# Late expert tiles: earlier first transpose on the tensor engine, swapped turn banks, and routing-table arithmetic spread between the statistics on the vector engine

A Trainium2 kernel in raw Bass, reviewed for correctness before it was run.

## The reference

~~~python
import numpy as np
import jax
import jax.numpy as jnp
def _softmax(x, axis=-1):
    return jax.nn.softmax(x, axis=axis)
def _gelu(x):
    return jax.nn.gelu(x, approximate=True)
def _silu(x):
    return jax.nn.silu(x)
def _sigmoid(x):
    return jax.nn.sigmoid(x)
def _layernorm(x, axis=-1, eps=1e-05):
    m = jnp.mean(x, axis=axis, keepdims=True)
    v = jnp.var(x, axis=axis, keepdims=True)
    return (x - m) / jnp.sqrt(v + eps)
def _scatter_add(tgt, idx, src, axis=0):
    return tgt.at[idx].add(src)
def _segment_sum(src, seg, n):
    return jax.ops.segment_sum(src, seg, n)
kernel_name = 'mk_decoder_postln_d1_seqx_r4_cb35d7'
def setup_inputs(seed: int=0):
    np.random.seed(seed)
    _w = jnp.asarray
    def _rec_inputs():
        import jax
        import jax.numpy as jnp
        _rk = jax.random.key(seed)
        x = -9.806e-05 + 1 * jax.random.normal(jax.random.fold_in(_rk, 1), (4, 1024, 256), jnp.float32)
        _lenS = 1024 - jax.random.randint(jax.random.fold_in(_rk, 7), (4,), 0, max(1, 1024 // 4) + 1, jnp.int32)
        _lenS2 = 64 - jax.random.randint(jax.random.fold_in(_rk, 8), (4,), 0, max(1, 64 // 4) + 1, jnp.int32)
        _ctx_1024P = jax.random.normal(jax.random.fold_in(_rk, 11), (4, 16, 256), jnp.float32)
        _ctx_1024c = jax.random.dirichlet(jax.random.fold_in(_rk, 511), 0.3 * jnp.ones((16,), jnp.float32), (4, 64))
        _ctx_1024t = jnp.einsum('bsk,bkd->bsd', _ctx_1024c, _ctx_1024P)
        _ctx_1024t = _ctx_1024t * jax.lax.rsqrt(jnp.mean(jnp.square(_ctx_1024t)) + 1e-12) * 0.953939
        ctx_1024 = -1.52775e-05 + 0.999936 * (_ctx_1024t + 0.3 * jax.random.normal(jax.random.fold_in(_rk, 611), (4, 64, 256), jnp.float32))
        return (x, ctx_1024)
    x, ctx_1024 = _rec_inputs()
    def _L0_attn_setup():
        import jax, jax.numpy as jnp
        import numpy as np
        LN_EPS = 1e-05
        def _forward(x, W_in, conv_w, conv_b, a_param, W_out, ln_w, ln_b):
            B, T, D = x.shape
            K = conv_w.shape[-1]
            proj = jnp.einsum('btd,ed->bte', x, W_in)
            gate, val = (proj[..., :D], proj[..., D:])
            g = jax.nn.sigmoid(gate)
            v = jax.lax.conv_general_dilated(val.transpose(0, 2, 1), conv_w, window_strides=(1,), padding=[(K // 2, K // 2)], feature_group_count=D, dimension_numbers=('NCH', 'OIH', 'NCH'))
            v = (v + conv_b[None, :, None]).transpose(0, 2, 1)
            a = jnp.tanh(a_param)
            gv = g * v
            def step(h, u):
                h = a * h + u
                return (h, h)
            h0 = jnp.zeros((B, D), dtype=x.dtype)
            _, y = jax.lax.scan(step, h0, gv.transpose(1, 0, 2))
            y = y.transpose(1, 0, 2)
            res = x + jnp.einsum('btd,ed->bte', y, W_out)
            mu = jnp.mean(res, axis=-1, keepdims=True)
            var = jnp.mean(jnp.square(res - mu), axis=-1, keepdims=True)
            return (res - mu) * jax.lax.rsqrt(var + LN_EPS) * ln_w + ln_b
        key = jax.random.key(seed)
        ks = jax.random.split(key, 6)
        B, T, D, K = (8, 512, 256, 5)
        x = jax.random.normal(ks[0], (B, T, D), dtype=jnp.float32)
        W_in = jax.random.normal(ks[1], (2 * D, D), dtype=jnp.float32) * (1.0 / np.sqrt(D))
        conv_w = jax.random.normal(ks[2], (D, 1, K), dtype=jnp.float32) * (1.0 / np.sqrt(K))
        conv_b = jax.random.normal(ks[3], (D,), dtype=jnp.float32) * 0.1
        a_param = jax.random.normal(ks[4], (D,), dtype=jnp.float32)
        W_out = jax.random.normal(ks[5], (D, D), dtype=jnp.float32) * (1.0 / np.sqrt(D))
        ln_w = jnp.ones((D,), dtype=jnp.float32)
        ln_b = jnp.zeros((D,), dtype=jnp.float32)
        return {'x': x, 'W_in': W_in, 'conv_w': conv_w, 'conv_b': conv_b, 'a_param': a_param, 'W_out': W_out, 'ln_w': ln_w, 'ln_b': ln_b}
    _L0_attn_all = _L0_attn_setup()
    _L0_attn_in = {k: v for k, v in _L0_attn_all.items() if k in ('W_in', 'conv_w', 'conv_b', 'a_param', 'W_out', 'ln_w', 'ln_b')}
    del _L0_attn_all
    def _L0_xattn_setup():
        import jax, jax.numpy as jnp
        import numpy as np
        D = 256
        NUM_ITERS = 3
        EPS = 1e-06
        SCALE = D ** (-0.5)
        def rmsnorm(x, w, eps=EPS):
            return x * jax.lax.rsqrt(jnp.mean(x * x, axis=-1, keepdims=True) + eps) * w
        def gru_cell(x, h, wih, whh, bih, bhh):
            gx = x @ wih.T + bih
            gh = h @ whh.T + bhh
            xr, xz, xn = jnp.split(gx, 3, axis=-1)
            hr, hz, hn = jnp.split(gh, 3, axis=-1)
            r = jax.nn.sigmoid(xr + hr)
            z = jax.nn.sigmoid(xz + hz)
            n = jnp.tanh(xn + r * hn)
            return (1.0 - z) * n + z * h
        key = jax.random.key(seed)
        ks = jax.random.split(key, 8)
        B, K, M, d = (8, 64, 1024, D)
        w_std = d ** (-0.5)
        return {'slots': jax.random.normal(ks[0], (B, K, d), jnp.float32), 'P': jax.random.normal(ks[1], (B, M, d), jnp.float32), 'Wq': jax.random.normal(ks[2], (d, d), jnp.float32) * w_std, 'Wk': jax.random.normal(ks[3], (d, d), jnp.float32) * w_std, 'Wv': jax.random.normal(ks[4], (d, d), jnp.float32) * w_std, 'gru_wih': jax.random.normal(ks[5], (3 * d, d), jnp.float32) * w_std, 'gru_whh': jax.random.normal(ks[6], (3 * d, d), jnp.float32) * w_std, 'gru_bih': jnp.zeros((3 * d,), jnp.float32), 'gru_bhh': jnp.zeros((3 * d,), jnp.float32), 'slot_norm_w': jnp.ones((d,), jnp.float32), 'input_norm_w': jnp.ones((d,), jnp.float32)}
    _L0_xattn_all = _L0_xattn_setup()
    _L0_xattn_in = {k: v for k, v in _L0_xattn_all.items() if k in ('Wq', 'Wk', 'Wv', 'gru_wih', 'gru_whh', 'gru_bih', 'gru_bhh', 'slot_norm_w', 'input_norm_w')}
    del _L0_xattn_all
    def _L0_ffn_setup():
        import jax, jax.numpy as jnp
        import numpy as np
        B, S, H, E = (2, 2048, 256, 8)
        SCALE = 0.5
        key = jax.random.key(seed)
        k1, k2 = jax.random.split(key)
        x = jax.random.normal(k1, (B, S, H), dtype=jnp.float32)
        gate_w = jax.random.normal(k2, (E, H), dtype=jnp.float32) * 0.02
        coeff = SCALE * (1.0 + 0.05 * jnp.arange(E, dtype=jnp.float32))
        expert_w = coeff[:, None, None] * jnp.eye(H, dtype=jnp.float32)
        return {'x': x, 'gate_w': gate_w, 'expert_w': expert_w}
    _L0_ffn_all = _L0_ffn_setup()
    _L0_ffn_in = {k: v for k, v in _L0_ffn_all.items() if k in ('gate_w', 'expert_w')}
    del _L0_ffn_all
    return {'x': x, 'ctx_1024': ctx_1024, 'L0_attn_W_in': _L0_attn_in['W_in'], 'L0_attn_conv_w': _L0_attn_in['conv_w'], 'L0_attn_conv_b': _L0_attn_in['conv_b'], 'L0_attn_a_param': _L0_attn_in['a_param'], 'L0_attn_W_out': _L0_attn_in['W_out'], 'L0_attn_ln_w': _L0_attn_in['ln_w'], 'L0_attn_ln_b': _L0_attn_in['ln_b'], 'L0_xattn_Wq': _L0_xattn_in['Wq'], 'L0_xattn_Wk': _L0_xattn_in['Wk'], 'L0_xattn_Wv': _L0_xattn_in['Wv'], 'L0_xattn_gru_wih': _L0_xattn_in['gru_wih'], 'L0_xattn_gru_whh': _L0_xattn_in['gru_whh'], 'L0_xattn_gru_bih': _L0_xattn_in['gru_bih'], 'L0_xattn_gru_bhh': _L0_xattn_in['gru_bhh'], 'L0_xattn_slot_norm_w': _L0_xattn_in['slot_norm_w'], 'L0_xattn_input_norm_w': _L0_xattn_in['input_norm_w'], 'L0_ffn_gate_w': _L0_ffn_in['gate_w'], 'L0_ffn_expert_w': _L0_ffn_in['expert_w']}
def reference(x, ctx_1024, L0_attn_W_in, L0_attn_conv_w, L0_attn_conv_b, L0_attn_a_param, L0_attn_W_out, L0_attn_ln_w, L0_attn_ln_b, L0_xattn_Wq, L0_xattn_Wk, L0_xattn_Wv, L0_xattn_gru_wih, L0_xattn_gru_whh, L0_xattn_gru_bih, L0_xattn_gru_bhh, L0_xattn_slot_norm_w, L0_xattn_input_norm_w, L0_ffn_gate_w, L0_ffn_expert_w):
    import jax
    import jax.numpy as jnp
    def _L0_attn_ref(x, W_in, conv_w, conv_b, a_param, W_out, ln_w, ln_b):
        import jax, jax.numpy as jnp
        import numpy as np
        LN_EPS = 1e-05
        def _forward(x, W_in, conv_w, conv_b, a_param, W_out, ln_w, ln_b):
            B, T, D = x.shape
            K = conv_w.shape[-1]
            proj = jnp.einsum('btd,ed->bte', x, W_in)
            gate, val = (proj[..., :D], proj[..., D:])
            g = jax.nn.sigmoid(gate)
            v = jax.lax.conv_general_dilated(val.transpose(0, 2, 1), conv_w, window_strides=(1,), padding=[(K // 2, K // 2)], feature_group_count=D, dimension_numbers=('NCH', 'OIH', 'NCH'))
            v = (v + conv_b[None, :, None]).transpose(0, 2, 1)
            a = jnp.tanh(a_param)
            gv = g * v
            def step(h, u):
                h = a * h + u
                return (h, h)
            h0 = jnp.zeros((B, D), dtype=x.dtype)
            _, y = jax.lax.scan(step, h0, gv.transpose(1, 0, 2))
            y = y.transpose(1, 0, 2)
            res = x + jnp.einsum('btd,ed->bte', y, W_out)
            mu = jnp.mean(res, axis=-1, keepdims=True)
            var = jnp.mean(jnp.square(res - mu), axis=-1, keepdims=True)
            return (res - mu) * jax.lax.rsqrt(var + LN_EPS) * ln_w + ln_b
        return _forward(x, W_in, conv_w, conv_b, a_param, W_out, ln_w, ln_b)
    def _L0_xattn_ref(slots, P, Wq, Wk, Wv, gru_wih, gru_whh, gru_bih, gru_bhh, slot_norm_w, input_norm_w):
        import jax, jax.numpy as jnp
        import numpy as np
        D = 256
        NUM_ITERS = 3
        EPS = 1e-06
        SCALE = D ** (-0.5)
        def rmsnorm(x, w, eps=EPS):
            return x * jax.lax.rsqrt(jnp.mean(x * x, axis=-1, keepdims=True) + eps) * w
        def gru_cell(x, h, wih, whh, bih, bhh):
            gx = x @ wih.T + bih
            gh = h @ whh.T + bhh
            xr, xz, xn = jnp.split(gx, 3, axis=-1)
            hr, hz, hn = jnp.split(gh, 3, axis=-1)
            r = jax.nn.sigmoid(xr + hr)
            z = jax.nn.sigmoid(xz + hz)
            n = jnp.tanh(xn + r * hn)
            return (1.0 - z) * n + z * h
        Pn = rmsnorm(P, input_norm_w)
        k_proj = Pn @ Wk.T
        v_proj = Pn @ Wv.T
        for _ in range(NUM_ITERS):
            sn = rmsnorm(slots, slot_norm_w)
            q_proj = sn @ Wq.T
            scores = jnp.einsum('bkd,bmd->bkm', q_proj, k_proj) * SCALE
            attn = jax.nn.softmax(scores, axis=-2)
            attn = attn / (jnp.sum(attn, axis=-1, keepdims=True) + EPS)
            updates = jnp.einsum('bkm,bmd->bkd', attn, v_proj)
            slots = gru_cell(updates, slots, gru_wih, gru_whh, gru_bih, gru_bhh)
        return slots
    def _L0_ffn_ref(x, gate_w, expert_w):
        import jax, jax.numpy as jnp
        import numpy as np
        B, S, H, E = (2, 2048, 256, 8)
        SCALE = 0.5
        scores = jnp.einsum('bsh,eh->bse', x, gate_w)
        chosen = jnp.argmax(scores, axis=-1)
        onehot = jax.nn.one_hot(chosen, gate_w.shape[0], dtype=x.dtype)
        expert_out = jnp.einsum('bsh,efh->bsef', x, expert_w)
        return x + jnp.einsum('bsef,bse->bsf', expert_out, onehot)
    x = _layernorm(x + _L0_attn_ref(x, L0_attn_W_in, L0_attn_conv_w, L0_attn_conv_b, L0_attn_a_param, L0_attn_W_out, L0_attn_ln_w, L0_attn_ln_b), axis=-1)
    x = _layernorm(x + _L0_xattn_ref(x, ctx_1024, L0_xattn_Wq, L0_xattn_Wk, L0_xattn_Wv, L0_xattn_gru_wih, L0_xattn_gru_whh, L0_xattn_gru_bih, L0_xattn_gru_bhh, L0_xattn_slot_norm_w, L0_xattn_input_norm_w), axis=-1)
    x = _layernorm(x + _L0_ffn_ref(x, L0_ffn_gate_w, L0_ffn_expert_w), axis=-1)
    return x
_drawn_inputs = setup_inputs
def setup_inputs(seed=0):
    import zlib
    import numpy as np
    out = dict(_drawn_inputs(seed))
    spreads = {'L0_attn_ln_w': (1.0, 0.2),
     'L0_attn_ln_b': (0.0, 0.1),
     'L0_xattn_gru_bih': (0.0, 0.1),
     'L0_xattn_gru_bhh': (0.0, 0.1),
     'L0_xattn_slot_norm_w': (1.0, 0.6),
     'L0_xattn_input_norm_w': (1.0, 0.2)}
    factors = {'L0_ffn_gate_w': 8.0}
    for name, (base, spread) in spreads.items():
        noise = np.random.default_rng([zlib.crc32(name.encode()), seed]).standard_normal(out[name].shape)
        drawn = base * np.exp(spread * noise) if base else spread * noise
        out[name] = jnp.asarray(drawn.astype(out[name].dtype))
    for name, factor in factors.items():
        out[name] = (out[name] * factor).astype(out[name].dtype)
    return out
~~~

## The kernel before

This version passed the check below.

Parts that the change does not touch are left out, as marked.

~~~python
from contextlib import ExitStack
import concourse.bass as bass
from concourse import mybir
ALU = mybir.AluOpType
ACT = mybir.ActivationFunctionType
F32 = mybir.dt.float32
F32R = mybir.dt.float32r
I32 = mybir.dt.int32
AX_X = mybir.AxisListType.X
P = 128
BANK = 512
EPS_LN = 1e-5
EPS_RMS = 1e-6
EPS_ATTN = 1e-6
B = 4
ITERS = 3
RSQRT_SEED = 0x5F3759DF
PASSES = ((0, 0), (1, 0), (0, 1))
def decoder_layer(nc, x, xT, ctxT, vecs, w_inT, w_outT, wq, wkT, wvT, wihT, whhT, gateT, expertT,
                  lnw, lnb, ident_in, order_in, out, x1_dram):
    TOK, D = x.shape
    M = ctxT.shape[1] // B
    T = TOK // B
    C = D // P
    J = T // BANK
    TJ = BANK // P
    NT = T // P
    G3 = wihT.shape[1]
    E = gateT.shape[1]
    K = 5
    HALO = K // 2
    V_CB, V_A, V_SN, V_IN, V_BIH, V_BHH = K, K + 1, K + 2, K + 3, K + 4, K + 7
    NV = K + 10
    STEPS = ITERS * B
    U = J * C
    SCALE = float(D) ** -0.5
    ROW = D + 2
    REGION = P + TOK
    NS = E + 1
    CW = P + NS
    NTL = TOK // P + E - 1
    TG = 3
    NG = NTL // TG
    SKIP = 65536
# ... lines 45 to 50 left out
    rows = nc.dram_tensor("sorted_rows", (E * REGION + P, ROW), F32, kind="Internal").ap()
    ew_dram = nc.dram_tensor("expert_plus", (D, E * D), F32, kind="Internal").ap()
# ... lines 53 to 58 left out
    with root:
        def space(stack, side=None):
            def sb(name, shape, dt=F32):
                return stack.enter_context(nc.sbuf_tensor(name, shape, dt, side=side))
            return sb
        def sem(name):
            return root.enter_context(nc.semaphore(name))
        sb = space(root)
        psum = root.enter_context(nc.psum_tensor("psum", [P, 8, BANK], F32))
# ... lines 68 to 96 left out
        RSQRT_OPS = 12
# ... lines 98 to 182 left out
        i_col = sb4("i_col", [P, 1])
        i_tile = sb4("i_tile", [P, NTL])
        region = sb4("region", [P, E + 1])
        reset8 = sb4("reset8", [P, E, NT + 1])
# ... lines 187 to 192 left out
        R_B, Z_B, HN_B, XN_B, S_B = 0, 2, 4, 5, 6
        PAIRS = ITERS * 2
        QU = 2 * U
        NB = 2 * J
        LAST = PAIRS - 1
        UL = QU * LAST
        ew = full[:, :, 0:2, :].rearrange("p c b t -> p c (b t)")
        GROUPS = ((0, NT), (NT, NT), (2 * NT, NT), (3 * NT, TJ), (3 * NT + TJ, TJ))
        NGRP = len(GROUPS)
        BANK_OF = (6, 7, 6, 7, 6, 7, 6, 7, 6, 7, 6, 6, 7, 6, 7, 6, 7, 6, 7, 7, 6, 7, 6, 7, 7, 6, 7, 6, 7, 6, 4, 5)
        BEFORE = (None, None, 0, 1, 2, 3, 4, 5, 6, 7, 8, 10, None, 11, 12, 13, 14, 15, 16, 18, None, 19, 20, 21,
                  23, None, 24, 25, 26, 27, None, None)
        DEST_BEFORE = {12: 1, 20: 3, 25: 5}
        RANK_B = (7, 6, 6, 0, 0)
        RANK_AFTER = (9, 17, 22, None, 30)
        SOON = 3
        NSOON = 5 * TG
        NE = NSOON // TG
        NLAST = NTL - NSOON
        corner = ssq[:, 0:C * E].rearrange("p (c e) -> p c e", c=C)
        def hot(g):
            return hot8[g % 2] if g < 3 else hot4[g % 2]
        def cum(g):
            return cum8[g % 2] if g < 3 else cum4[g % 2]
        def rank_rows(g):
            n = GROUPS[g][1]
            return psum[:, RANK_B[g], 0:E * n].rearrange("p (e t) -> p e t", e=E)
        def counts(g):
            return psum[:, RANK_B[g], E * NT:E * NT + E]
        def row_slot(n):
            return n % (3 * NT)
        def table(r, w):
            return gru[:, r, 0:w]
        cnt, tiles_e, ends, firsts, left = (table(2, 5 * E)[:, i * E:(i + 1) * E] for i in range(5))
        bounds = gru[:, 3, 0:2 * (E + 1)].rearrange("p (a e) -> p a e", a=2)
        rises = gru[:, 4, 0:2 * E].rearrange("p (a e) -> p a e", a=2)
        passed = gru[:, 0, 0:NLAST * E].rearrange("p (i e) -> p i e", e=E)
        climbs = gru[:, 1, 0:2 * NLAST * E].rearrange("p (a i e) -> p a i e", a=2, e=E)
        t_two = gru[:, 5, 0:2 * NLAST].rearrange("p (a i) -> p a i", a=2)
        t_exp, t_row, t_min, t_cnt = (gru[:, 6, i * NLAST:(i + 1) * NLAST] for i in range(4))
        t_base, t_off, t_dup = (gru[:, 7, i * NLAST:(i + 1) * NLAST].bitcast(I32) for i in range(3))
        def part(p):
            if p < NG - 1:
                return p % 2, slice(0, TG)
            return (NG - 1) % 2, slice(0, TG - 1) if p == NG - 1 else slice(TG - 1, TG)
        def turned(i):
            return psum[:, 1 if i < NSOON else i % 2, 0:D]
        def expert_out(i):
            return psum[:, 2 + i % 6, 0:D]
        def X(u):
            return gru[:, u % 3, :]
        def Z(u):
            return gru[:, 3 + u % 3, :]
        def DF(u):
            return gru[:, 6 + u % 2, :]
        def blk(j):
            return slice(j * BANK, (j + 1) * BANK)
        def seq(k, h):
            return 2 * (k % 2) + h
        def place(q):
            return q // U, (q // C) % J, q % C
        def block_of(i):
            return i // J, blk(i % J)
        def pair_banks(t):
            return t[:].rearrange("p (j n) -> p j n", j=J)
        tmp.close()
        p1 = ExitStack()
        sb1 = space(p1)
        wi = sb1("w_in", [P, C, 2 * D])
        xt = sb1("x_tm", [P, NT, D])
        wo = sb1("w_out", [P, C, D])
        lw = sb1("ln_w", [P, D])
        lb = sb1("ln_b", [P, D])
        sb1("res_place", [P, 6 * NT])
        res = sb1("res", [P, 2, NT, D])
        gates = sb1("gates", [P, 2, C, T])
        st6 = sb1("st6", [P, NT, 6])
        mvs = sb1("mvs", [P, 2, NT, 2])
        rss = sb1("rss", [P, 2, NT])
        nms = sb1("nms", [P, 2, NT])
        acol = sb1("acol", [P, C])
        rrs = sb1("rrs", [P, B, NT])
        ring = ExitStack()
        sbg = space(ring, "right")
# ... lines 277 to 282 left out
        nm3 = sbg("nm3", [P, 2, TG])
        oidx = sbg("out_index", [P, 4, TG], I32)
        a_cnt, a_full, a_ends, a_first, a_from, a_rise = (
            sbg(f"soon_{name}", [P, E]) for name in ("cnt", "full", "ends", "first", "from", "rise"))
        a_passed = sbg("soon_passed", [P, NSOON, E])
        a_exp, a_row = sbg("soon_exp", [P, NSOON]), sbg("soon_row", [P, NSOON])
        a_base, a_off = sbg("soon_base", [P, NSOON], I32), sbg("soon_off", [P, NSOON], I32)
        ring.close()
        p2 = ExitStack()
# ... lines 292 to 300 left out
        HG = G3 // 2
        BM = B * M
        CT = C * T
        H_AT, L_AT = 2 * CT, 2 * CT
# ... lines 305 to 321 left out
        GB, VB, OB = 0, 2, 4
        TBS = (6, 7, 0, 1)
        TAPS = K - 1
        H2 = NT // 2
        WINDOWS = ((0, 1, 1, 0), (0, 2, 2, 1), (1, 2, 0, 2), (0, 1, 3, 0), (1, 2, 0, 3), (0, 1, 4, 0), (1, 2, 0, 4))
        FIRST = (0, 1, 3, 5)
        SECOND = (1, 2, 4, 6)
        def turn_bank(i):
            return TBS[i % 4] if i < 2 * H2 else TBS[i % 2]
        def value_bank(i):
            return TBS[i % 2] if i < B else VB + i % 2
        def half(h):
            return slice(h * M, (h + 1) * M)
# ... lines 335 to 338 left out
        with nc.Block(no_gpsimd_drain=True) as block:
            @block.sync
            def _(sp):
# ... lines 342 to 414 left out
                def row_of(i):
                    at = a_base[0:1, i:i + 1] if i < NSOON else t_base[0:1, i - NSOON:i - NSOON + 1]
                    return sp.value_load(at)
                def gather(i, at_row, signal):
# ... lines 419 to 421 left out
                for g in range(SOON):
                    sp.wait_ge(row_out[g], 16 * GROUPS[g][1])
                for i in range(NSOON):
                    if i >= 4 * TG and i % TG == 0:
                        sp.wait_ge(turn_mm, i - 3 * TG)
                        sp.wait_ge(idx_done, i // TG - 3)
                    gather(i, places[i] if i < TG else row_of(i), gat_in[i // TG % 4])
                sp.wait_ge(base_set, 2)
                places = [row_of(NSOON + i) for i in range(TG)]
                for g in range(SOON, NGRP):
                    sp.wait_ge(row_out[g], 16 * GROUPS[g][1])
                for g in range(NE, NG):
                    sp.wait_ge(turn_mm, TG * (g - 3))
                    sp.wait_ge(idx_done, g - 3)
                    for t in range(TG):
                        i = TG * g + t
                        gather(i, places[t] if g == NE else row_of(i), gat_first[t] if g == NE else gat_in[g % 4])
                for r in range(4):
                    sp.wait_ge(out_saved[r], 16 * TG * len(range(r, NG, 4)))
            @block.scalar
            def _(act):
# ... lines 443 to 682 left out
                def normalise(p):
# ... lines 684 to 688 left out
                    for t in range(tiles_of.start, tiles_of.stop):
                        i = TG * g + t
                        act.activation(og[:, i % (4 * TG), :], expert_out(i), ACT.Identity,
                                       bias=nm3[:, r, t:t + 1], scale=rs3[:, r, t:t + 1]).then_inc(out_ready, 1)
                        if g < NE and t < TG - 1 and TG * g + 6 + t < NSOON:
                            copy_turned(TG * g + 6 + t)
                act.wait_ge(bias_set, C)
# ... lines 696 to 819 left out
                normalise(0)
                for g in range(1, NE):
                    inverse(g)
                    if TG * (g + 1) + 2 < NSOON:
                        copy_turned(TG * (g + 1) + 2)
                    normalise(g)
                for p in range(NE, NG + 1):
                    inverse(p)
                    normalise(p)
            @block.gpsimd
            def _(pool):
# ... lines 831 to 913 left out
                def count_tables():
                    pool.wait_ge(out_mm, NT * B)
                    f32_iota(tri[:], [[1, P]], 0, -1)
                    f32_iota(i_col[:], [[1, 1]], 0, 1)
                    f32_iota(i_tile[:], [[P, NTL]], 0, 0)
                    f32_iota(region[:], [[REGION, E + 1]], P - 1, 0)
                    pool.iota(tok[:], [[P, B * NT]], base=0, channel_multiplier=1).then_inc(rc_set, 1)
                def one_tables():
# ... lines 922 to 924 left out
                    pool.wait_ge(rc_set, 8)
                    pool.tensor_scalar(tri[:], tri[:], 0.0, None, ALU.is_ge).then_inc(rc_set, 1)
                    pool.memset(reset8[:, :, 0:1], 0.0).then_inc(rc_set, 1)
                    pool.memset(reset4[:, :, 0:1], 0.0).then_inc(rc_set, 1)
# ... lines 929 to 952 left out
                for k in range(1, LAST):
# ... lines 954 to 962 left out
                    for m in range(3):
# ... lines 964 to 968 left out
                        if later:
                            low(k, m, 1)
                        else:
                            add_x1(m)
                add_x1(3)
# ... lines 974 to 982 left out
            def _(pe):
# ... lines 984 to 1084 left out
                def spread(f, bank):
                    pe.wait_ge(rr_act, 4 * f + 4)
                    if f == 0:
                        pe.wait_ge(res_done, H2 * (B - 1))
                    else:
                        pe.wait_ge(x1_hi, H2 * B)
                    for t in range(NT):
# ... lines 1092 to 1119 left out
                def first_hidden(q, gate, bank):
                    if gate == 0:
                        pe.wait_ge(x1_low, 2 * H2 - 1 + q)
                        pe.wait_ge(wh_lo, 1)
                    else:
                        pe.wait_ge(vp_lo, 2 * B - 1 + q)
                    h, j, c = place(q)
# ... lines 1127 to 1214 left out
                def token_tile(n):
# ... lines 1216 to 1219 left out
                    if i < 4:
                        pe.wait_ge(w_add, i + 1)
                    else:
                        pe.wait_ge(w_mid, i - 3)
                    token_bank(n)
# ... lines 1225 to 1235 left out
                def late_slots(n):
                    b, i = n // NT, n // TJ
                    for c in range(C):
                        if c == 0:
                            pe.wait_ge(s_dve, UL + QU - 1)
                        elif n % TJ < TJ // 2:
                            pe.wait_ge(s_half, 1)
                        else:
                            pe.wait_ge(s_dve, UL + QU)
                        last = pe.matmul(token_part(n, c), full[:, c, b, token_cols(n, NT)], eyeg[:, c, :],
                                         start=False, stop=True, skip_group_check=True)
                    last.then_inc(tile_mm, 1)
                def ranks(g):
                    n = GROUPS[g][1]
                    pe.wait_ge(route, 7 * (g + 1))
                    if RANK_AFTER[g] is None:
                        pe.wait_ge(r_act, UL + QU - 1)
                    else:
                        pe.wait_ge(score_ev, RANK_AFTER[g] + 1)
                        pe.wait_ge(row_ev, RANK_AFTER[g] + 1)
# ... lines 1256 to 1261 left out
                def unit(k, q, between=None):
# ... lines 1263 to 1298 left out
                    if not late:
                        if u > 0:
                            pe.wait_ge(t_dve, u)
                        else:
                            pe.wait_ge(res_done, H2 * B)
                        run(HN_B, hidden(2)).then_inc(hn_mm, 1)
# ... lines 1305 to 1317 left out
                    run(Z_B + u % 2, update(1), start=False).then_inc(z_mm, 1)
                def turn(i):
                    g, t = i // TG, i % TG
                    if g == NE:
                        pe.wait_ge(gat_first[t], 16)
                    elif t == 0:
                        pe.wait_ge(gat_in[g % 4], 16 * TG * len([o for o in range(g % 4, g + 1, 4) if o != NE]))
                    if i == 0:
                        pe.wait_ge(r_act, UL + QU)
                    elif i < NSOON:
                        pe.wait_ge(turn_ev, i)
                    else:
                        pe.wait_ge(base_set, 2)
                        pe.wait_ge(turn_ev, i - 1)
# ... lines 1332 to 1335 left out
                def offset_of(i):
                    if i == 0:
                        pe.wait_ge(more_set, 1)
                    if i == NSOON:
                        pe.wait_ge(more_set, 2)
                    at = a_off[0:1, i:i + 1] if i < NSOON else t_off[0:1, i - NSOON:i - NSOON + 1]
                    return pe.value_load(at)
                def expert(i, off):
# ... lines 1344 to 1380 left out
                        unit(k, 7)
                def tiles_after(*these):
                    def run_tiles():
                        for n in these:
                            token_tile(n)
                    return run_tiles
                def ranks_then(g, n):
                    def both():
                        ranks(g)
                        token_tile(n)
                    return both
                gate_mean()
                unit(LAST - 1, 7, {"XN": tiles_after(0, 1)})
                token_tile(2)
                unit(LAST, 0, {"R": tiles_after(3), "HN": tiles_after(4), "XN": tiles_after(5)})
                token_tile(6)
                unit(LAST, 1, {"R": tiles_after(7), "HN": tiles_after(8), "XN": tiles_after(9)})
                token_tile(10)
                unit(LAST, 2, {"R": ranks_then(0, 11), "HN": tiles_after(12), "XN": tiles_after(13)})
                token_tile(14)
                unit(LAST, 3, {"R": tiles_after(15), "HN": tiles_after(16), "XN": tiles_after(17)})
                token_tile(18)
                unit(LAST, 4, {"R": ranks_then(1, 19), "XN": tiles_after(20)})
                token_tile(21)
                token_tile(22)
                unit(LAST, 5, {"R": tiles_after(23), "ZH": lambda: ranks(2)})
                unit(LAST, 6, {"XN": tiles_after(24)})
                token_tile(25)
                unit(LAST, 7, {"R": tiles_after(26), "HN": tiles_after(27)})
                for n in range(28, 32):
                    late_input(n)
                ranks(3)
                turn(0)
                for n in range(28, 32):
                    late_slots(n)
                for i in range(NSOON):
                    off = offset_of(i)
                    if i + 1 < NSOON:
                        turn(i + 1)
                    expert(i, off)
                    if i == 0:
                        ranks(4)
                turn(NSOON)
                turn(NSOON + 1)
                off = offset_of(NSOON)
                for i in range(NSOON, NTL):
                    expert(i, off)
                    if i + 1 < NTL:
                        off = offset_of(i + 1)
                    if i + 2 < NTL:
                        turn(i + 2)
            @block.vector
            def _(dve):
                def tap_step(b, c, i):
                    n = C * b + c
                    dve.wait_ge(tap_act, n + 1)
                    if i:
                        dve.wait_ge(conv, TAPS * n + i)
                    dve.scalar_tensor_tensor(out=cvs[b % 2][:, c, :], in0=val[:, c, i + 1:i + 1 + T],
                                             scalar=col(c, i + 1), in1=cvs[b % 2][:, c, :], op0=ALU.mult,
                                             op1=ALU.add).then_inc(conv, 1)
                def taps(b, c):
                    for i in range(TAPS):
                        tap_step(b, c, i)
                def scan(b, c):
                    n = C * b + c
                    if c == 0:
                        dve.wait_ge(gated_half, b + 1)
                    else:
                        dve.wait_ge(gate_ev, J * n + J)
                        dve.wait_ge(conv, TAPS * (n + 1))
                        dve.tensor_tensor(cvs[b % 2][:, c, :], cvs[b % 2][:, c, :], gates[:, b % 2, c, :],
                                          ALU.mult).then_inc(gated, 1)
                        dve.wait_ge(gated, b + 1)
                    dve.tensor_tensor_scan(out=gates[:, b % 2, c, :], data0=acol[:, c:c + 1].broadcast_to([P, T]),
                                           data1=cvs[b % 2][:, c, :], initial=0.0, op0=ALU.mult,
                                           op1=ALU.add).then_inc(scanned, 1)
                def residual_part(b, q):
                    if q == 0:
                        dve.wait_ge(xt_in[b % 2], 16 * J * (b // 2 + 1))
# ... lines 1461 to 1641 left out
                def mix(k, q, between=None):
                    h, j, c = place(q)
                    u = QU * k + q
                    if k == LAST and q > 2:
                        dve.wait_ge(n_act, u + 1)
                        dve.tensor_tensor(DF(u), full[:, c, seq(k, h), blk(j)], X(u), ALU.subtract).then_inc(d_dve, 1)
                        dve.wait_ge(d_dve, q - 2)
                    else:
                        dve.wait_ge(d_pool, u + 1)
                    if between is not None:
# ... lines 1652 to 1695 left out
                def choose_best(g):
# ... lines 1697 to 1704 left out
                    link(dve.reduce_max(v, points, AX_X))
                    link(dve.tensor_tensor(r, points, each(v), ALU.is_ge))
                    link(dve.tensor_tensor(r, r, ranked, ALU.mult))
                    link(dve.reduce_max(v, r, AX_X))
                    link(dve.tensor_tensor(h1[:, :, 1:1 + n].rearrange("p e t -> p t e"), r, each(v), ALU.is_equal))
                def choose_sums(g):
                    link = Chain(dve, route, 7 * g + 5)
                    h1, c1 = hot(g), cum(g)
                    if g == 0:
                        dve.wait_ge(rc_set, 11 + 2 * C)
                        link(dve.tensor_scalar(h1[:, :, 0], region[:, 0:E], 1.0 / P, None, ALU.mult))
                    else:
                        link(dve.tensor_copy(h1[:, :, 0], cum(g - 1)[:, :, GROUPS[g - 1][1]]))
                    flat = [a.rearrange("p e t -> p (e t)") for a in (c1[:], (reset8 if g < 3 else reset4)[:], h1[:])]
                    link(dve.tensor_tensor_scan(out=flat[0], data0=flat[1], data1=flat[2], initial=0.0,
                                                op0=ALU.mult, op1=ALU.add))
# ... lines 1721 to 1738 left out
                def add_block(i):
# ... lines 1740 to 1742 left out
                    dve.tensor_tensor(full[:, :, b, cols], full[:, :, b, cols], x1b[:, i % 2],
                                      ALU.add).then_inc(w_mid, 1)
                def by_expert(a, n):
                    return a.rearrange("p (i e) -> p i e", i=1).broadcast_to([P, n, E])
                def by_tile(a, n):
                    return a.rearrange("p (i e) -> p i e", e=1).broadcast_to([P, n, E])
                def soon_counts(link):
                    dve.wait_ge(rank_mm, SOON)
                    link(dve.tensor_tensor(a_cnt[:].bitcast(I32), counts(SOON - 1), region[:, 0:E], ALU.subtract))
                def soon_full(link):
                    whole = a_cnt[:].bitcast(I32)
                    link(dve.memset(a_rise[:], 0.0))
                    link(dve.tensor_scalar(whole, whole, -P, None, ALU.bitwise_and))
                    link(dve.tensor_copy(a_full[:], whole))
                def soon_firsts(link):
                    link(dve.tensor_tensor_scan(out=a_ends[:], data0=ones_f[:, 0:E], data1=a_full[:], initial=0.0,
                                                op0=ALU.mult, op1=ALU.add))
                    link(dve.tensor_tensor(a_first[:], a_ends[:], a_full[:], ALU.subtract))
                    link(dve.tensor_tensor(a_from[:], region[:, 0:E], a_first[:], ALU.subtract))
                def soon_passed(link):
                    link(dve.tensor_tensor(a_rise[:, 0:E - 1], a_from[:, 1:E], a_from[:, 0:E - 1], ALU.subtract))
                    link(dve.tensor_tensor(a_passed[:], by_tile(i_tile[:, 0:NSOON], NSOON), by_expert(a_ends[:], NSOON),
                                           ALU.is_ge))
                    link(dve.reduce_sum(a_exp[:], a_passed[:], AX_X))
                def soon_places(link):
                    link(dve.tensor_tensor(a_passed[:], a_passed[:], by_expert(a_rise[:], NSOON), ALU.mult))
                    link(dve.reduce_sum(a_row[:], a_passed[:], AX_X))
                    link(dve.scalar_tensor_tensor(out=a_row[:], in0=a_row[:], scalar=a_from[:, 0:1],
                                                  in1=i_tile[:, 0:NSOON], op0=ALU.add, op1=ALU.add))
                    dve.tensor_scalar(a_base[:], a_row[:], 1.0, None, ALU.add).then_inc(base_set, 1)
                    dve.tensor_scalar(a_off[:], a_exp[:], float(D), None, ALU.mult).then_inc(more_set, 1)
                def first_counts(link):
                    whole = tiles_e.bitcast(I32)
                    dve.wait_ge(rank_mm, NGRP)
                    link(dve.tensor_scalar(left, a_first[:], -1.0, float(NSOON * P), ALU.mult, ALU.add))
                    link(dve.scalar_tensor_tensor(out=left, in0=left, scalar=0.0, in1=a_full[:], op0=ALU.max,
                                                  op1=ALU.min))
                    link(dve.tensor_tensor(cnt, counts(NGRP - 1), region[:, 0:E], ALU.subtract))
                    link(dve.tensor_scalar(whole, cnt, float(P - 1), None, ALU.add))
                def next_counts(link):
                    whole = tiles_e.bitcast(I32)
                    link(dve.tensor_scalar(whole, whole, -P, None, ALU.bitwise_and))
                    link(dve.tensor_copy(tiles_e, whole))
                    link(dve.tensor_tensor(left, tiles_e, left, ALU.subtract))
                    link(dve.tensor_tensor_scan(out=ends, data0=ones_f[:, 0:E], data1=left, initial=0.0,
                                                op0=ALU.mult, op1=ALU.add))
                    link(dve.tensor_tensor(firsts, ends, tiles_e, ALU.subtract))
                def last_counts(link):
                    link(dve.tensor_scalar(bounds[:, 0, E:E + 1], region[:, E:E + 1], 0.0, None, ALU.add))
                    link(dve.tensor_scalar(bounds[:, 1, E:E + 1], region[:, E:E + 1], -float(P), None, ALU.add))
                    link(dve.tensor_tensor(bounds[:, 0, 0:E], region[:, 0:E], firsts, ALU.subtract))
                    link(dve.scalar_tensor_tensor(out=bounds[:, 1, 0:E], in0=cnt, scalar=-float(P), in1=region[:, 0:E],
                                                  op0=ALU.add, op1=ALU.add))
                    link(dve.tensor_tensor(rises, bounds[:, :, 1:E + 1], bounds[:, :, 0:E], ALU.subtract))
                def last_places(link):
                    both = [P, 2, NLAST, E]
                    link(dve.tensor_tensor(passed, by_tile(i_tile[:, 0:NLAST], NLAST), by_expert(ends, NLAST), ALU.is_ge))
                    link(dve.tensor_tensor(
                        climbs, passed.rearrange("p (a i) e -> p a i e", a=1).broadcast_to(both),
                        rises.rearrange("p a (i e) -> p a i e", i=1).broadcast_to(both), ALU.mult))
                    link(dve.reduce_sum(t_two, climbs, AX_X))
                def last_rows(link):
                    link(dve.scalar_tensor_tensor(out=t_row, in0=t_two[:, 0], scalar=bounds[:, 0, 0:1],
                                                  in1=i_tile[:, 0:NLAST], op0=ALU.add, op1=ALU.add))
                    link(dve.scalar_tensor_tensor(out=t_min, in0=t_two[:, 1], scalar=bounds[:, 1, 0:1], in1=t_row,
                                                  op0=ALU.add, op1=ALU.min))
                    dve.tensor_scalar(t_base, t_min, 1.0, None, ALU.add).then_inc(base_set, 1)
                    link(dve.reduce_sum(t_exp, passed, AX_X))
                    dve.tensor_scalar(t_off, t_exp, float(E - 1), float(D), ALU.min, ALU.mult).then_inc(more_set, 1)
                    link(dve.tensor_tensor(t_cnt, t_row, t_min, ALU.subtract))
                    link(dve.tensor_scalar(t_dup, t_cnt, i_col[:], float(SKIP), ALU.is_gt, ALU.mult))
                def copy_late(i):
                    dve.wait_ge(turn_mm, i + 1)
                    dve.wait_ge(y_mm, i - TG + 1)
                    dve.tensor_copy(wT[:, i % TG].rearrange("p c n -> p (c n)"), turned(i)).then_inc(turn_ev, 1)
                def statistics(i):
                    dve.wait_ge(y_mm, i + 1)
                    dve.bn_stats(st3[:, i % TG, :], expert_out(i)).then_inc(bn_done, 1)
                    dve.wait_ge(bn_done, i + 1)
                    dve.bn_aggr(mv3[:, i // TG % 2, i % TG, :], st3[:, i % TG, :]).then_inc(agg, 1)
                def ring_part(g, at_col):
                    s0 = TG * (g % 4)
                    return gat[:, s0:s0 + TG, at_col]
                def variance(p):
                    r, t = part(p)
                    g = min(p, NG - 1)
                    dve.wait_ge(agg, TG * g + t.stop)
                    dve.tensor_tensor(mv3[:, r, t, 1], mv3[:, r, t, 1], ring_part(g, D)[:, t],
                                      ALU.add).then_inc(var_done, 1)
                def out_index(g):
                    if g >= 4:
                        dve.wait_ge(out_saved[g % 4], 16 * TG * (g // 4))
                    dve.wait_ge(turn_ev, TG * (g + 1))
                    if g < NE:
                        dve.tensor_copy(oidx[:, g % 4, :], ring_part(g, D + 1).bitcast(I32)).then_inc(idx_done, 1)
                    else:
                        dve.tensor_tensor(oidx[:, g % 4, :], ring_part(g, D + 1).bitcast(I32),
                                          t_dup[:, TG * (g - NE):TG * (g - NE + 1)], ALU.add).then_inc(idx_done, 1)
                def offset(p):
                    r, t = part(p)
                    dve.wait_ge(rs_done, p + 1)
                    if p > 1:
                        dve.wait_ge(out_ready, TG * (min(p, NG - 1) - 1))
                    dve.scalar_tensor_tensor(out=nm3[:, r, t], in0=mv3[:, r, t, 0], scalar=-1.0,
                                             in1=rs3[:, r, t], op0=ALU.mult, op1=ALU.mult).then_inc(nm_done, 1)
                candidate(0, 0)
                second(3, 1, 2)
# ... lines 1850 to 1951 left out
                hidden_part(LAST, 5)
                input_part(LAST, 5)
                destinations(2)
                link = Chain(dve, tab, 0)
                soon_counts(link)
                side(2)
                settle(LAST, 5)
                add_block(6)
                hidden_part(LAST, 6)
                soon_full(link)
                input_part(LAST, 6)
                score(24)
                soon_firsts(link)
                mix(LAST, 6, soon_passed)
                score(25)
                score(26)
                link = Chain(dve, tab, 10)
                soon_places(link)
                hidden_part(LAST, 7)
                score(27)
                input_part(LAST, 7)
                choose_best(3)
                mix_last(lambda: choose_sums(3))
                side(3)
                destinations(3)
                for n in range(28, 32):
                    score(n)
                choose(4)
                statistics(0)
                side(4)
                destinations(4)
                first_counts(link)
                statistics(1)
                next_counts(link)
                statistics(2)
                variance(0)
                out_index(0)
                statistics(TG)
                offset(0)
                statistics(TG + 1)
                statistics(TG + 2)
                variance(1)
                out_index(1)
                last_counts(link)
                offset(1)
                statistics(2 * TG)
                last_places(link)
                statistics(2 * TG + 1)
                last_rows(link)
                statistics(2 * TG + 2)
                variance(2)
                out_index(2)
                offset(2)
                for g in range(3, NE):
                    for t in range(TG):
                        statistics(TG * g + t)
                    variance(g)
                    out_index(g)
                    if g < NE - 1:
                        offset(g)
                copy_late(NSOON)
                copy_late(NSOON + 1)
                offset(NE - 1)
                for i in range(NSOON, NTL - 1):
                    g, t = i // TG, i % TG
                    if i + 2 < NTL:
                        copy_late(i + 2)
                    statistics(i)
                    if t == 0 and g > NE:
                        offset(g - 1)
                    if t == TG - 1:
                        variance(g)
                        out_index(g)
                out_index(NG - 1)
                variance(NG - 1)
                offset(NG - 1)
                statistics(NTL - 1)
                variance(NG)
                offset(NG)
        p1.close()
        p2.close()
_NAMES = ['x', 'xT', 'ctxT', 'vecs', 'w_inT', 'w_outT', 'wq', 'wkT', 'wvT', 'wihT', 'whhT', 'gateT', 'expertT',
          'lnw', 'lnb', 'ident', 'order']
def kernel(x, ctx_1024, L0_attn_W_in, L0_attn_conv_w, L0_attn_conv_b, L0_attn_a_param, L0_attn_W_out, L0_attn_ln_w,
           L0_attn_ln_b, L0_xattn_Wq, L0_xattn_Wk, L0_xattn_Wv, L0_xattn_gru_wih, L0_xattn_gru_whh,
           L0_xattn_gru_bih, L0_xattn_gru_bhh, L0_xattn_slot_norm_w, L0_xattn_input_norm_w, L0_ffn_gate_w,
           L0_ffn_expert_w):
    import numpy as np
    import concourse.bacc as bacc
    from concourse import mybir
    from concourse.bass_utils import run_bass_kernel_spmd
    x_, ctx_ = np.asarray(x), np.asarray(ctx_1024)
    d = x_.shape[-1]
    rows = x_.reshape(-1, d)
    vecs = np.concatenate(
        [np.asarray(L0_attn_conv_w).reshape(d, -1)]
        + [np.asarray(v).reshape(-1, d).T for v in (L0_attn_conv_b, L0_attn_a_param, L0_xattn_slot_norm_w,
                                                    L0_xattn_input_norm_w, L0_xattn_gru_bih, L0_xattn_gru_bhh)],
        axis=1).reshape(2, 128, -1).transpose(1, 0, 2)
    experts = np.asarray(L0_ffn_expert_w)
    n_exp = experts.shape[0]
    arrays = {
# ... lines 2054 to 2061 left out
        'order': np.tile(np.arange(n_exp, 0, -1, dtype=np.float32), (128, 1)),
# ... lines 2063 to 2065 left out
    for name in _NAMES:
        a = np.ascontiguousarray(arrays[name])
        maps[f"in_{name}"] = a
        args.append(nc.dram_tensor(f"in_{name}", a.shape, mybir.dt.from_np(a.dtype), kind="ExternalInput").ap())
    out = nc.dram_tensor("out_0", rows.shape, mybir.dt.float32, kind="ExternalOutput").ap()
    x1 = nc.dram_tensor("x1_scratch", rows.shape, mybir.dt.float32, kind="Internal").ap()
# ... lines 2072 to 2075 left out
~~~

## The change

The change removes the bubble where the ring of early tiles (0 to 14) hands over to the late tiles (15 to 38). The transpose of tile 15 is issued one step earlier, ahead of expert 14, and goes to PSUM bank 0 so that it need not wait for bank 1. The routing-table arithmetic is cut into small pieces placed between `statistics` calls. `copy_late(15)` moves ahead of `statistics(14)`, so the weights for expert 15 are ready sooner.

~~~diff
--- before.py
+++ after.py
@@ -235,9 +235,9 @@
             if p < NG - 1:
                 return p % 2, slice(0, TG)
             return (NG - 1) % 2, slice(0, TG - 1) if p == NG - 1 else slice(TG - 1, TG)
         def turned(i):
-            return psum[:, 1 if i < NSOON else i % 2, 0:D]
+            return psum[:, 1 if i < NSOON else (i + 1) % 2, 0:D]
         def expert_out(i):
             return psum[:, 2 + i % 6, 0:D]
         def X(u):
             return gru[:, u % 3, :]
@@ -1414,14 +1414,12 @@
                 for n in range(28, 32):
                     late_slots(n)
                 for i in range(NSOON):
                     off = offset_of(i)
-                    if i + 1 < NSOON:
-                        turn(i + 1)
+                    turn(i + 1)
                     expert(i, off)
                     if i == 0:
                         ranks(4)
-                turn(NSOON)
                 turn(NSOON + 1)
                 off = offset_of(NSOON)
                 for i in range(NSOON, NTL):
                     expert(i, off)
@@ -1783,8 +1781,9 @@
                     whole = tiles_e.bitcast(I32)
                     link(dve.tensor_scalar(whole, whole, -P, None, ALU.bitwise_and))
                     link(dve.tensor_copy(tiles_e, whole))
                     link(dve.tensor_tensor(left, tiles_e, left, ALU.subtract))
+                def next_ends(link):
                     link(dve.tensor_tensor_scan(out=ends, data0=ones_f[:, 0:E], data1=left, initial=0.0,
                                                 op0=ALU.mult, op1=ALU.add))
                     link(dve.tensor_tensor(firsts, ends, tiles_e, ALU.subtract))
                 def last_counts(link):
@@ -1793,23 +1792,28 @@
                     link(dve.tensor_tensor(bounds[:, 0, 0:E], region[:, 0:E], firsts, ALU.subtract))
                     link(dve.scalar_tensor_tensor(out=bounds[:, 1, 0:E], in0=cnt, scalar=-float(P), in1=region[:, 0:E],
                                                   op0=ALU.add, op1=ALU.add))
                     link(dve.tensor_tensor(rises, bounds[:, :, 1:E + 1], bounds[:, :, 0:E], ALU.subtract))
-                def last_places(link):
+                def last_passed(link):
+                    link(dve.tensor_tensor(passed, by_tile(i_tile[:, 0:NLAST], NLAST), by_expert(ends, NLAST), ALU.is_ge))
+                def last_climbs(link):
                     both = [P, 2, NLAST, E]
-                    link(dve.tensor_tensor(passed, by_tile(i_tile[:, 0:NLAST], NLAST), by_expert(ends, NLAST), ALU.is_ge))
                     link(dve.tensor_tensor(
                         climbs, passed.rearrange("p (a i) e -> p a i e", a=1).broadcast_to(both),
                         rises.rearrange("p a (i e) -> p a i e", i=1).broadcast_to(both), ALU.mult))
+                def last_sums(link):
                     link(dve.reduce_sum(t_two, climbs, AX_X))
                 def last_rows(link):
                     link(dve.scalar_tensor_tensor(out=t_row, in0=t_two[:, 0], scalar=bounds[:, 0, 0:1],
                                                   in1=i_tile[:, 0:NLAST], op0=ALU.add, op1=ALU.add))
                     link(dve.scalar_tensor_tensor(out=t_min, in0=t_two[:, 1], scalar=bounds[:, 1, 0:1], in1=t_row,
                                                   op0=ALU.add, op1=ALU.min))
+                def last_base():
                     dve.tensor_scalar(t_base, t_min, 1.0, None, ALU.add).then_inc(base_set, 1)
+                def last_experts(link):
                     link(dve.reduce_sum(t_exp, passed, AX_X))
                     dve.tensor_scalar(t_off, t_exp, float(E - 1), float(D), ALU.min, ALU.mult).then_inc(more_set, 1)
+                def last_twice(link):
                     link(dve.tensor_tensor(t_cnt, t_row, t_min, ALU.subtract))
                     link(dve.tensor_scalar(t_dup, t_cnt, i_col[:], float(SKIP), ALU.is_gt, ALU.mult))
                 def copy_late(i):
                     dve.wait_ge(turn_mm, i + 1)
@@ -1985,34 +1989,44 @@
                 next_counts(link)
                 statistics(2)
                 variance(0)
                 out_index(0)
-                statistics(TG)
+                next_ends(link)
                 offset(0)
-                statistics(TG + 1)
-                statistics(TG + 2)
+                statistics(3)
+                last_counts(link)
+                statistics(4)
+                statistics(5)
                 variance(1)
                 out_index(1)
-                last_counts(link)
+                last_passed(link)
                 offset(1)
-                statistics(2 * TG)
-                last_places(link)
-                statistics(2 * TG + 1)
-                last_rows(link)
-                statistics(2 * TG + 2)
+                statistics(6)
+                last_climbs(link)
+                statistics(7)
+                last_sums(link)
+                statistics(8)
                 variance(2)
                 out_index(2)
+                last_rows(link)
                 offset(2)
-                for g in range(3, NE):
-                    for t in range(TG):
-                        statistics(TG * g + t)
-                    variance(g)
-                    out_index(g)
-                    if g < NE - 1:
-                        offset(g)
+                last_base()
+                statistics(9)
+                last_experts(link)
+                statistics(10)
+                last_twice(link)
+                statistics(11)
+                variance(3)
+                out_index(3)
+                offset(3)
+                statistics(12)
+                statistics(13)
                 copy_late(NSOON)
+                statistics(14)
+                variance(4)
+                out_index(4)
                 copy_late(NSOON + 1)
-                offset(NE - 1)
+                offset(4)
                 for i in range(NSOON, NTL - 1):
                     g, t = i // TG, i % TG
                     if i + 2 < NTL:
                         copy_late(i + 2)
~~~

## The check

The check is the build for the chip, then a run in the instruction-level simulator with its race detector on. The run must end, and the outputs must be finite and agree with the reference within bounds. The ways it can end:

A. it passes
B. a data race: two accesses to the same memory (SBUF, PSUM or DRAM) that nothing orders, a PSUM bank conflict among them
C. a semaphore race: a wait that different increments can meet, or an increment or clear that is not ordered with a wait and can change what the wait sees
D. deadlock or hang: instructions wait on each other for ever, whether the build finds the cycle, the simulator stops, or the run times out
E. NaN or inf turns up in an output or on the way
F. wrong values: finite, but they differ from the reference by more than the check allows
G. a read of memory that was never written or still holds another tile's data, or an access out of bounds
H. the build refuses the kernel: no space, an operand or instruction that the hardware rules do not allow, or a check of the builder such as low-precision accumulation
I. the chip stops the program with an error

## The review, before the run

Constants: NTL = 39, TG = 3, NSOON = 15, NE = 5, NLAST = 24.

**Table arithmetic.** The linked operations keep their order: `first_counts`, `next_counts`, `next_ends`, `last_counts`, `last_passed`, `last_climbs`, `last_sums`, `last_rows`, `last_experts`, `last_twice`. Their number is unchanged, so the `tab` chain still counts correctly. `last_base` follows the linked write of `t_min`. `t_dup` is complete before `out_index(5)`, its first reader. Safe.

**Bank 0.** Tile 15 now lands in bank 0, which held `ranks(3)` and `ranks(4)`. The vector engine reads those in `destinations(3)`, `destinations(4)` and `first_counts`, all ahead of `last_base`. `turn(15)` waits `base_set` for 2. Before the change, tile 16 used bank 0 under the same wait. Safe.

**Bank 1.** Tile 14 sits in bank 1 and tile 16 now follows it. `turn(16)` waits `turn_ev` for 15, which is meant to say that copy 14 has finished.

**Deadlock.** `turn(15)` needs `gat_first[0]`, `base_set` 2 and `turn_ev` 14. The gather needs `turn_mm` 6, `idx_done` 2 and all row groups. The vector engine supplies its share before it blocks in `copy_late(15)`. `copy_late(15)` needs `turn_mm` 16 and `y_mm` 13, both available before expert 14. Copy 14 needs `inverse(3)`, which follows `variance(3)`. No cycle.

**wT slots.** `copy_late(15)` overwrites slot 0 after `y_mm` 13, so expert 12 is done. `copy_late(16)` overwrites slot 1 after 14. Safe.

**st3, mv3, nm3.** `variance` still waits for `agg` before each slot is reused, and each `offset` keeps its place relative to the group that reuses its half. Safe.

**turn_ev, the least trusted place.** Two engines raise this semaphore: the scalar engine through `copy_turned` for tiles 0 to 14, and the vector engine through `copy_late` from tile 15.

The scalar order is: 6 and 7 in `normalise(0)`; 8 after `inverse(1)`; 9 and 10; 11 after `inverse(2)`; 12 and 13 in `normalise(2)`; 14 after `inverse(3)`.

Before the change, `turn(NSOON)` followed `expert(14)`. That expert consumes copy 14, so it must wait for `turn_ev` 15. Hence `turn_mm` 16 implied that copy 14 was finished, and `copy_late(15)` was always the 16th increment.

Now `turn(i + 1)` at i = 14 precedes `expert(14, off)`. Its own wait is `pe.wait_ge(turn_ev, i - 1)`, that is 14, which covers copies 0 to 13 only.

`copy_late(15)` then waits for `turn_mm` 16 and `y_mm` 13. The vector work just ahead of it adds little:
- `offset(3)` waits `rs_done` 4, which `inverse(3)` raises before copy 14, and `out_ready` 6.
- `statistics(13)` waits `y_mm` 14; expert 13 needs copy 13 only.
- `out_index(4)`, which waits `turn_ev` 15, comes later.

Nothing therefore orders scalar copy 14 against vector copy 15. Both can raise `turn_ev` from 14 to 15. The wait for 15 in front of expert 14 can be met by copy 15 while `wT[:, 2]` still holds tile 11. `turn(16)` could likewise overwrite bank 1 while copy 14 reads it.

In simulated time the scalar copy probably wins: it starts once `inverse(3)` and turn 14 are done, while the vector engine still has two statistics to finish. The values would then be right, but the ordering rests on timing. A detector that examines which increments may satisfy a wait should object. The rest of the code avoids such waits, for example with a separate `gat_first[t]` per tile.

The bodies of `expert` and `copy_turned` are not shown. Their waits can be inferred from `turn(i)` and `copy_late`. An extra wait in `expert(14)` would not help, since `copy_late(15)` does not depend on expert 14.

Numerics, shapes and dtypes are unchanged.

Chances: A 17%, B 8%, C 68%, D 3%, E 1%, F 2%, G 0.5%, H 0.5%, I 0%.

Forecast: C

## The result

The version failed with a semaphore race.

~~~text
SemaphoreRace: DVE (I-6978) increments semaphore 239:turn_ev from 15 to 16 and is not ordered after PE (I-4801)'s wait for it >= 15, which can be met by Activation (I-1529) (incremented it to 15) and also by this update: on hardware the wait may pass after either.
~~~

## The repair

A later version passed the same check. Against the failing version:

~~~diff
--- before.py
+++ after.py
@@ -1812,18 +1812,20 @@
                 def last_experts(link):
                     link(dve.reduce_sum(t_exp, passed, AX_X))
                     dve.tensor_scalar(t_off, t_exp, float(E - 1), float(D), ALU.min, ALU.mult).then_inc(more_set, 1)
                 def last_twice(link):
                     link(dve.tensor_tensor(t_cnt, t_row, t_min, ALU.subtract))
                     link(dve.tensor_scalar(t_dup, t_cnt, i_col[:], float(SKIP), ALU.is_gt, ALU.mult))
                 def copy_late(i):
                     dve.wait_ge(turn_mm, i + 1)
                     dve.wait_ge(y_mm, i - TG + 1)
+                    if i == NSOON:
+                        dve.wait_ge(turn_ev, NSOON)
                     dve.tensor_copy(wT[:, i % TG].rearrange("p c n -> p (c n)"), turned(i)).then_inc(turn_ev, 1)
                 def statistics(i):
                     dve.wait_ge(y_mm, i + 1)
                     dve.bn_stats(st3[:, i % TG, :], expert_out(i)).then_inc(bn_done, 1)
                     dve.wait_ge(bn_done, i + 1)
                     dve.bn_aggr(mv3[:, i // TG % 2, i % TG, :], st3[:, i % TG, :]).then_inc(agg, 1)
                 def ring_part(g, at_col):
                     s0 = TG * (g % 4)
                     return gat[:, s0:s0 + TG, at_col]
~~~

## Why

**The fault.** `turn_ev` counts finished copies of transposed tiles, and two engines raise it. The scalar engine copies the early tiles, 0 to 14 (`copy_turned`). The vector engine copies from tile 15 on: `dve.tensor_copy(wT[:, i % TG]...).then_inc(turn_ev, 1)` in `copy_late`. A wait for 15 is meant to say that copies 0 to 14 are done. It says so only if the vector engine's first increment cannot come before the scalar engine's fifteenth.

By the printed scalar code, copies 6 and 7 fall in `normalise(0)`. Copy 8 follows `inverse(1)`, 9 and 10 fall in `normalise(1)`, 11 follows `inverse(2)`, 12 and 13 fall in `normalise(2)`, and 14 follows `inverse(3)`. Copies 0 to 5 are in lines left out; that the scalar engine makes them too is inferred.

**What held the order before.** On the vector engine, `copy_late(NSOON)` came after the loop over `g in range(3, NE)`. Its last trip ran `statistics(14)`, which waits `y_mm` 15, and `out_index(4)`, which waits `turn_ev` for TG * 5 = 15. The vector engine had therefore seen 15 itself before it added anything. On the tensor engine, `turn(NSOON)` also stood after `expert(14)`.

**What the change removed.**
- `copy_late(NSOON)` now stands after `statistics(13)`, ahead of `statistics(14)` and `out_index(4)`.
- `turn(i + 1)` now runs for i = 14, ahead of `expert(14, off)`. It waits `pe.wait_ge(turn_ev, i - 1)`, which is 14 for tile 15.

`copy_late(15)` is left with `turn_mm` 16 and `y_mm` 13. Neither says that scalar copy 14 is done. With the count at 14, either copy can raise it to 15.

**The message.** In the run the scalar copy came first: Activation brought `turn_ev` to 15, then the DVE took it from 15 to 16. The checker objects because a tensor-engine wait for 15 could equally have been met by the DVE's update. The printed code has one such wait, in `turn(16)` (16 - 1 = 15). `expert(14)` probably has another, but its body is left out. Which of the two is I-4801 is not settled.

**The repair.** The lines `if i == NSOON:` and `dve.wait_ge(turn_ev, NSOON)` make the vector engine see 15 before its first increment. Every increment up to 15 is then the scalar engine's, and any wait for 15 again means that copy 14 is done. The DVE's update is still not ordered after the tensor engine's wait, but it can no longer be what meets it. This cures the fault rather than silencing the check. Later vector copies follow in the vector engine's own order, so one guarded wait is enough.

The wait closes no cycle. Copy 14 needs `turn(14)`, which is issued before `expert(13)`, whose result `statistics(13)` has already awaited. It also follows `inverse(3)`, and `variance(3)` is earlier on the vector engine. The repaired version passed.

**What has no part in it.** The split of the table arithmetic into `next_ends`, `last_passed`, `last_base` and the rest plays no part. The new bank choice in `turned` does not cause the message. It lets tile 15 be turned while bank 1 still holds tile 14, and it adds to what a wrong passage could damage, since tiles 14 and 16 now share bank 1.

By the visible lines, moving `copy_late(NSOON)` back behind `out_index(4)` should also remove the race, even with the earlier `turn(15)`. Not run.

## On a chip

It could do harm if vector copy 15 finished before scalar copy 14: if the left-out body of `expert` waits `turn_ev` 15 for tile 14, as is likely, expert 14 could then use `wT` slot 2 while it still holds tile 11, and `turn(16)` could write bank 1 while the scalar engine reads it. The Trainium skill's page "PSUM — Partial Sum Buffer" says that a tensor-engine write meeting a scalar-engine read in one bank and quadrant raises an error and mostly gives the reader wrong data. In the run shown the scalar copy came first, so harm on a chip depends on timing and was not run.

## The review in hindsight

The review was right in letter, semaphore and the two engines. The step that decided it was to list who raises `turn_ev` and then ask what `copy_late(15)` still waits for: "Nothing therefore orders scalar copy 14 against vector copy 15. Both can raise `turn_ev` from 14 to 15." It also judged correctly that the scalar copy would probably win in simulated time, as the message's "from 15 to 16" shows.

One flaw is real. It explained the old order only through the tensor engine, from a wait inferred inside `expert(14)`. A stronger guard was in plain sight on the vector engine: the old code ran `out_index(4)`, with its wait for `turn_ev` 15, before `copy_late(NSOON)`. The review mentions only that this call "comes later" now. Comparing the two vector sequences would have shown a printed wait moving behind the increment it used to guard, with no need for the lines left out.

## What to carry to other kernels

When two engines raise one semaphore in turn, find the wait that hands the count from the first to the second, and check that it still stands before the second engine's first increment. Such a wait may sit in an unrelated helper, as `out_index` shows here, so moving a producer ahead of that helper can remove the order without deleting any wait. A run in which the increments happen to come in the right order does not show that they must: ask which increments could meet each wait. Here an explicit wait by the second engine for the first engine's final count, placed ahead of the second engine's first increment, restored the meaning of the count.
